# A change to a kernel

A Trainium2 kernel in raw Bass. Each change is traced through the code before it is run; then its result is given, and at the end why.

## The inputs

From the reference program:

~~~python
kernel_name = 'mk_hybrid_d2_jaxref_r8_d2ea3f'
~~~

The reference program's inputs, by name, type and shape:

~~~text
L0_attn_a_x: float32 [8, 256, 128]
L0_attn_a_W_dq: float32 [32, 128]
L0_attn_a_W_uq: float32 [128, 32]
L0_attn_a_W_dkv: float32 [32, 128]
L0_attn_a_W_uk: float32 [128, 32]
L0_attn_a_W_uv: float32 [128, 32]
L0_attn_a_W_o: float32 [128, 128]
L0_attn_b_Wq: float32 [128, 128]
L0_attn_b_bq: float32 [128]
L0_attn_b_Wk: float32 [128, 128]
L0_attn_b_bk: float32 [128]
L0_attn_b_Wv: float32 [128, 128]
L0_attn_b_bv: float32 [128]
L0_attn_b_Wf: float32 [16, 128]
L0_attn_b_bf: float32 [16]
L0_attn_b_Wo: float32 [128, 128]
L0_attn_b_bo: float32 [128]
L0_ffn_w_gate: float32 [352, 128]
L0_ffn_w_up: float32 [352, 128]
L0_ffn_w_down: float32 [128, 352]
L1_attn_a_lmlg: float32 [128]
L1_attn_a_theta: float32 [128]
L1_attn_a_last_conv_init: float32 [128]
L1_attn_b_w_qkv: float32 [128, 3072]
L1_attn_b_w_gate: float32 [128, 1024]
L1_attn_b_w_out: float32 [1024, 128]
L1_ffn_wqkv: float32 [2, 128, 1536]
L1_ffn_q_scale: float32 [2, 64]
L1_ffn_k_scale: float32 [2, 64]
L1_ffn_wo: float32 [2, 512, 128]
L1_ffn_ln_g: float32 [2, 128]
L1_ffn_ln_b: float32 [2, 128]
L1_ffn_w1: float32 [2, 128, 682]
L1_ffn_b1: float32 [2, 682]
L1_ffn_w2: float32 [2, 341, 128]
L1_ffn_b2: float32 [2, 128]
~~~

## The kernel

This version passes the check below. Parts that the changes do not touch are left out, as marked.

~~~python
from contextlib import ExitStack
import numpy as np
import concourse.bass as bass
from concourse import mybir
F32 = mybir.dt.float32
BF16 = mybir.dt.bfloat16
U32 = mybir.dt.uint32
ALU = mybir.AluOpType
ACT = mybir.ActivationFunctionType
AX = mybir.AxisListType
P = 128
NB = 8
NT = 2
T = NT * P
C = 128
EPS = 1e-5
TWO_PI_HI = 6.28125
TWO_PI_LO = 2 * np.pi - TWO_PI_HI
N_SETUP = 31 + 7 + 6
N_SETUP_THETA = 29
PI_DOWN = 3.1415925
NEG = -1e30
AH, AHD, KVL, QL = 16, 8, 32, 32
FI = 352
NCH = 3
FBL = 16
WBL = 3 * NCH * P // FBL
CQ = 3 * C + 16
FH, FHD = 8, 64
F_UNITS = 6
HID = 341
FCH = 114
FROWS = [FCH, FCH, HID - 2 * FCH]
LH, LHD = 16, 64
GROUPS = LH // 2
A_UNITS = 12
F_SCORE_BANKS, F_QK_BANKS = 2, (2, 3)
F_LAYOUT = []
for _l in range(2):
    F_LAYOUT += [(f"wqkv{_l}", 3 * FH * FHD), (f"wo{_l}", 4 * C), (f"w1_{_l}", 2 * HID), (f"w2_{_l}", 3 * C),
                 (f"ln_g{_l}", 1), (f"ln_b{_l}", 1), (f"b1_{_l}", 6), (f"b2_{_l}", C)]
G_LAYOUT = [("wqkvG", 3 * LH * LHD), ("wgG", LH * LHD), ("woG", 8 * C)]
def pack_views(tensor, layout):
    views, at = {}, 0
    for name, n in layout:
        views[name] = tensor[:, at:at + n]
        at += n
    return views
STAGES = 8
STAGED = ("attn_a", "forget", "win", "lin")
def attn_unit(u, groups):
    if u < groups:
        return 0, [u + groups * n for n in range(4)], P
    v = u - groups
    j, n = v % groups, v // groups
    return 1, [j + groups * (2 * n), j + groups * (2 * n + 1)], T
COUNTS = {
    "norm0": {"dve_chain": 5, "var_ready": 1, "rstd_ready": 1, "xh_ready": 1},
    "attn_a": {
        "dve_chain": 8, "var_ready": 1, "rstd_ready": 1, "xh_ready": 1,
        "stage_ready": 1, "xT_psum": 1, "xT_ready": 1, "misc_ready": 6, "misc_used": 6,
        "s_ready": A_UNITS, "max_ready": A_UNITS, "exp_ready": A_UNITS, "pt_ready": A_UNITS,
# ... lines 63 to 95 left out
PSUM_READ = {"norm0": [], "attn_a": ["exp_ready", "pt_copied", "misc_used", "o_used"],
# ... lines 97 to 101 left out
ANNOUNCES = {"mlp": "down_used", "win": "down_used"}
CREDITS = {"xT_ready": 1, "misc_used": 1, "exp_ready": 4, "pt_ready": 2, "pt_copied": 2,
           "pv_done": 2, "o_used": 1, "h_ready": 2, "down_used": 1, "hqT_psum": 1,
           "shift_done": 16, "f_ready": 3, "p_used": 4, "phi_done": 2, "lin_st": 2, "lin_av": 2, "lin_y": 2}
NAMES = sorted({n for c in COUNTS.values() for n in c})
class Val:
    def __init__(self, sems, plan, at_stage):
        self.sems, self.counts = sems, COUNTS[plan[at_stage]]
        self.base = {n: CREDITS.get(n, 0) + NB * sum(COUNTS[k].get(n, 0) for k in plan[:at_stage])
                     for n in NAMES}
    def at(self, name, i, k):
        assert self.base[name] + k > 0 or (isinstance(i, int) and i * self.counts[name] + self.base[name] + k > 0), (name, k)
        return i * self.counts.get(name, 0) + self.base[name] + k
    def before(self, name):
        return self.base[name]
class Chain:
    def __init__(self, eng, val, name, i):
        self.eng, self.val, self.name, self.i, self.n = eng, val, name, i, 0
    def mark(self, ins):
        self.n += 1
        ins.then_inc(self.val.sems[self.name], 1)
        return self.n
    def wait(self, n):
        self.eng.wait_ge(self.val.sems[self.name], self.val.at(self.name, self.i, n))
    def link(self, ins):
        self.wait(self.mark(ins))
    def close(self):
        want = self.val.counts.get(self.name, 0)
        assert self.n == want, (self.name, self.n, want)
def build(nc, x, out, consts, w, plan):
    with ExitStack() as ctx:
        def sb(name, shape, dt=F32):
            return ctx.enter_context(nc.sbuf_tensor(name, shape, dt))
        sems = {n: ctx.enter_context(nc.semaphore(n)) for n in NAMES}
        def sem(name):
            return ctx.enter_context(nc.semaphore(name))
        x_loaded, w_loaded, g_loaded, shift_started, out_stored = sem("x_loaded"), sem("w_loaded"), sem("g_loaded"), sem("shift_started"), sem("out_stored")
        setup_pe, setup_dve, setup_act, setup_pool = (sem("setup_pe"), sem("setup_dve"), sem("setup_act"), sem("setup_pool"))
        bank = [ctx.enter_context(nc.psum_tensor(f"bank{n}", [P, 512], F32)) for n in range(8)]
# ... lines 141 to 169 left out
        tmp |= carve("arena_history", [[("cK", [NB, NT, C]), ("cV", [NB, NT, C]), ("prod", [NB, NT * C])],
                                       [("packG", [w["packG"].shape[1]])]])
        X = sb("X", [P, NB, NT, C])
        XH = sb("XH", [P, NB, NT, C])
        stats = sb("stats", [P, NT, 6])
        mv = sb("mv", [P, NT, 2])
        var = sb("var", [P, NT])
        rstd = sb("rstd", [P, NT])
        hvar = sb("hvar", [P, NT])
        hrstd = sb("hrstd", [P, NT])
        scratch = sb("scratch", [P, 1])
        mhalf = sb("mhalf", [P, 32])
        xst = sb("xst", [P, NT, C])
        xT = sb("xT", [P, T])
        ident = sb("ident", [P, P])
        identb = sb("identb", [P, P], BF16)
        masks = tmp["masks"]
        maskb = sb("maskb", [P, 2, 512], BF16)
        blk = sb("blk", [P, AH])
        wuqT = sb("wuqT", [QL, C]); wdq = sb("wdq", [QL, C]); wuk = sb("wuk", [C, KVL])
        wdkvT4 = sb("wdkvT4", [C, 4, KVL]); wdkv = sb("wdkv", [KVL, C])
        wuv = sb("wuv", [C, KVL]); woTa = sb("woTa", [C, C])
        mT = sb("mT", [C, C]); kblk = sb("kblk", [C, AH, KVL]); qproj = sb("qproj", [C, AH * KVL])
        ve = sb("ve", [KVL, C]); vproj = sb("vproj", [C, C]); keff = sb("keff", [C, KVL])
        ckvZ = tmp["ckvZ"]
        qT = tmp["qT"]
        vaug = sb("vaug", [P, NT, AH, AHD + 1])
        nmax = sb("nmax", [P, A_UNITS, 4])
        prob = sb("prob", [P, 2, 512])
# ... lines 199 to 235 left out
        HS = sb("HS", [P, NB, NT, C // 2])
# ... lines 237 to 245 left out
        ST = tmp["ST"]; rG4 = sb("rG4", [P, GROUPS, 4])
# ... lines 247 to 265 left out
        def credit(eng, *names):
            for n in names:
                eng.sem_inc(sems[n], CREDITS[n])
# ... lines 269 to 297 left out
        def _(pool):
            pool.memset(wraw[:], 0.0).then_inc(setup_pool, 1)
            pool.memset(mhalf[:], -0.5).then_inc(setup_pool, 1)
            pool.memset(vaug[:], 1.0).then_inc(setup_pool, 1)
            pool.memset(hq[:], 0.0).then_inc(setup_pool, 1)
            pool.memset(ones1[:], 1.0).then_inc(setup_pool, 1)
            pool.memset(decay[:], 1.0).then_inc(setup_pool, 1)
            pool.memset(s_im[:], 0.0).then_inc(setup_pool, 1)
            pool.memset(HS[:], 0.0).then_inc(setup_pool, 1)
            pool.memset(hT[:], 0.0).then_inc(setup_pool, 1)
            pool.memset(vG[:], 1.0).then_inc(setup_pool, 1)
            pool.memset(ckvZ[:], 0.0).then_inc(setup_pool, 1)
            pool.wait_ge(setup_pool, 11)
            for n, kind in enumerate(plan):
                v = vals[n]
                if kind == "conv":
                    pool.wait_ge(setup_dve, N_SETUP)
                    pool.wait_ge(setup_act, 4)
                    pool.memset(keysZ[:], 0.0).then_inc(setup_pool, 1)
                if "lin" in plan[n + 1:n + 2]:
                    pool.wait_ge(sems["down_used"], v.before("down_used"))
                    pool.memset(keysZ[:, 4:8], 0.0).then_inc(setup_pool, 1)
                def rstd_of_batch(i):
                    pool.wait_ge(sems["var_ready"], v.at("var_ready", i, 1))
                    pool.tensor_tensor(rstd[:], var[:], mhalf[:, 0:NT], ALU.pow).then_inc(sems["rstd_ready"], 1)
                def stage_copy(i):
                    ready = ANNOUNCES.get(plan[n - 1], "xh_ready")
                    pool.wait_ge(sems[ready], vals[n - 1].at(ready, i, 1))
                    pool.wait_ge(sems["xT_ready"], v.at("xT_ready", i, 0))
                    pool.tensor_copy(xst[:], XH[:, i]).then_inc(sems["stage_ready"], 1)
                def rope_pool(i):
                    for t in range(NT):
                        pool.wait_ge(sems["rope_ready"], v.at("rope_ready", i, t + 1))
                        pool.tensor_tensor(t1[:, t], t1[:, t], t2[:, t], ALU.add).then_inc(sems["rope_sum"], 1)
                        pool.wait_ge(sems["ssq_ready"], v.at("ssq_ready", i, t + 1))
                        pool.tensor_tensor(inv[:, t, :, 0], ssq[:, t, :, 0], mhalf[:, 0:16], ALU.pow).then_inc(sems["inv_ready"], 1)
                with pool.Fori(0, NB) as i:
                    if kind in STAGED:
                        stage_copy(i)
                    if kind == "win":
                        rope_pool(i)
                    if kind.startswith("mlp"):
                        pool.wait_ge(sems["hvar_ready"], v.at("hvar_ready", i, 1))
                        pool.tensor_tensor(hrstd[:], hvar[:], mhalf[:, 0:NT], ALU.pow).then_inc(sems["hrstd_ready"], 1)
                    if kind not in ("win", "mlp"):
                        rstd_of_batch(i)
        @block.vector
        def _(dve):
            def settle():
                dve.memset(scratch[:], 0.0)
            def normalise(v, i, ch):
# ... lines 349 to 358 left out
                dve.tensor_scalar(XH[:, i, 1], X[:, i, 1], mv[:, 1, 0:1], rstd[:, 1:2], ALU.subtract,
                                  ALU.mult).then_inc(sems["xh_ready"], 1)
            def attn_max(v, i, u, heads, keys, out_, banks):
                dve.wait_ge(sems["s_ready"], v.at("s_ready", i, u + 1))
                dve.tensor_reduce(out_[:, u, 0:heads], bank[u % banks][:].rearrange("p (h k) -> p h k", k=keys),
                                  AX.X, ALU.max, negate=True).then_inc(sems["max_ready"], 1)
            def attn_copy(v, i, u):
                dve.wait_ge(sems["pt_ready"], v.at("pt_ready", i, u + 1))
                dve.wait_ge(sems["pv_done"], v.at("pv_done", i, u - 1))
                dve.tensor_copy(probT[:, u % 2], bank[4 + u % 2][:]).then_inc(sems["pt_copied"], 1)
            def attn_a(v, i):
                ch = Chain(dve, v, "dve_chain", i)
                for s in range(A_UNITS + 2):
                    if s < A_UNITS:
                        _, heads, keys = attn_unit(s, 4)
                        attn_max(v, i, s, len(heads), keys, nmax, 4)
                    if s >= 2:
                        attn_copy(v, i, s - 2)
                dve.wait_ge(sems["pv_done"], v.at("pv_done", i, A_UNITS))
                o = bank[7][:, 0:NT * AH * 9].rearrange("p (t h d) -> p t h d", t=NT, d=9)
                ch.link(dve.reciprocal(rden[:], o[:, :, :, 8:9]))
                y = yA[:].rearrange("p t (h d) -> p t h d", d=8)
                ch.mark(dve.tensor_tensor(y[:, 0], o[:, 0, :, 0:8], rden[:, 0].broadcast_to([P, AH, 8]), ALU.mult))
                dve.tensor_tensor(y[:, 1], o[:, 1, :, 0:8], rden[:, 1].broadcast_to([P, AH, 8]), ALU.mult).then_inc(sems["o_used"], 1)
                dve.wait_ge(sems["o_used"], v.at("o_used", i, 1))
                ch.link(dve.tensor_tensor(X[:, i], X[:, i], yA[:], ALU.add))
                normalise(v, i, ch)
                ch.close()
            def quantise(dsts, src, nb, link):
                def blocks(a):
                    return a.rearrange("p (n k) -> p n k", k=FBL)
# ... lines 390 to 407 left out
            def residual(v, i, ch, src):
                dve.wait_ge(sems["down_ready"], v.at("down_ready", i, 1))
                dve.tensor_tensor(X[:, i].rearrange("p t c -> p (t c)"), X[:, i].rearrange("p t c -> p (t c)"),
                                  src, ALU.add).then_inc(sems["down_used"], 1)
                dve.wait_ge(sems["down_used"], v.at("down_used", i, 1))
                normalise(v, i, ch)
            def ffn4_x(v, i, vin):
                ch = Chain(dve, v, "quant_chain", i)
                dve.wait_ge(sems["xh_ready"], vin.at("xh_ready", i, 1))
                dve.wait_ge(sems["xT_ready"], v.at("xT_ready", i, 0))
                quantise([xq[:].rearrange("p (n k) -> p n k", k=FBL)], XH[:, i].rearrange("p t c -> p (t c)"),
                         NT * C // FBL, ch.link).then_inc(sems["xq_ready"], 1)
                ch.close()
            def ffn4_h(v, i, ch):
                for t in range(NT):
                    dve.wait_ge(sems["silu_ready"], v.at("silu_ready", i, t + 1))
                    dve.tensor_tensor(h[:, t], silu[:, t], bank[2 * t + 1][:, 0:FI], ALU.mult).then_inc(sems["h_ready"], 1)
                dve.wait_ge(sems["h_ready"], v.at("h_ready", i, NT))
                dve.wait_ge(sems["hqT_psum"], v.at("hqT_psum", i, 0))
                quantise([hq[:, t, 0:FI].rearrange("p (n k) -> p n k", k=FBL) for t in range(NT)],
                         h[:].rearrange("p t f -> p (t f)"), NT * FI // FBL, ch.link).then_inc(sems["hq_ready"], 1)
# ... lines 429 to 472 left out
            def rope_part(v, i, l, t, m):
                if m == 0:
                    dve.wait_ge(sems["sq_ready"], v.at("sq_ready", i, t + 1))
                def heads(a):
                    return a.rearrange("p (h d) -> p h d", d=FHD)
                a, cols = heads(bank[F_QK_BANKS[m]][:]), slice(512 * m, 512 * m + 512)
# ... lines 479 to 485 left out
            def norms(v, i, t, ch):
                ch.link(dve.tensor_reduce(ssq[:, t], sq[:, t].rearrange("p (h d) -> p h d", d=FHD), AX.X, ALU.add))
                dve.tensor_scalar(ssq[:, t], ssq[:, t], 1e-24, None, ALU.max).then_inc(sems["ssq_ready"], 1)
            def scaled(v, i, t):
                dve.wait_ge(sems["inv_ready"], v.at("inv_ready", i, t + 1))
                dve.wait_ge(sems["rope_sum"], v.at("rope_sum", i, t + 1))
                dve.tensor_tensor(qk[:, t].rearrange("p (h d) -> p h d", d=FHD), t1[:, t].rearrange("p (h d) -> p h d", d=FHD),
                                  inv[:, t].broadcast_to([P, 16, FHD]), ALU.mult).then_inc(sems["qk_ready"], 1)
            def win_first(v, l):
                sch = Chain(dve, v, "ssq_chain", 0)
                for t in range(NT):
                    rope_part(v, 0, l, t, 0)
                    rope_part(v, 0, l, t, 1)
                    norms(v, 0, t, sch)
                for t in range(NT):
                    scaled(v, 0, t)
                sch.close()
# ... lines 503 to 534 left out
            def mlp(v, i, l, vin, last):
                ch = Chain(dve, v, "dve_chain", i)
                dve.wait_ge(sems["shift_done"], vin.at("shift_done", i, 32))
                dve.wait_ge(sems["down_used"], vin.at("down_used", i, 1))
                settle()
                for t in range(NT):
                    ch.mark(dve.bn_stats(stats2[:, t, 0], XH[:, i, t, 0:64]))
                    ch.mark(dve.bn_stats(stats2[:, t, 1], HS[:, i, t]))
                ch.wait(ch.n)
                settle()
                for t in range(NT):
                    ch.mark(dve.bn_aggr(mv[:, t], stats2[:, t].rearrange("p a b -> p (a b)")))
                ch.wait(ch.n)
                dve.tensor_scalar(hvar[:], mv[:, :, 1], EPS, None, ALU.add).then_inc(sems["hvar_ready"], 1)
                dve.wait_ge(sems["hrstd_ready"], v.at("hrstd_ready", i, 1))
                dve.wait_ge(sems["xT_ready"], v.at("xT_ready", i, 0))
                for t in range(NT):
                    ch.mark(dve.tensor_scalar(hn[:, t, 0:64], XH[:, i, t, 0:64], mv[:, t, 0:1], hrstd[:, t:t + 1], ALU.subtract, ALU.mult))
                    ins = dve.tensor_scalar(hn[:, t, 64:128], HS[:, i, t], mv[:, t, 0:1], hrstd[:, t:t + 1], ALU.subtract, ALU.mult)
                    if t == 0:
                        ch.mark(ins)
                ins.then_inc(sems["hn_ready"], 1)
                for c in range(NCH):
                    n = FROWS[c]
                    dve.wait_ge(sems["gelu_ready"], v.at("gelu_ready", i, c + 1))
                    dve.scalar_tensor_tensor(ff[0:n, c], bank[c][0:n, 0:T], b1s[0:n, l, c:c + 1], gl[0:n, c], ALU.add,
                                             ALU.mult).then_inc(sems["f_ready"], 1)
                dve.wait_ge(sems["down_ready"], v.at("down_ready", i, 1))
                dve.tensor_tensor(XH[:, i].rearrange("p t c -> p (t c)"), XH[:, i].rearrange("p t c -> p (t c)"),
                                  bank[3][:, 0:T], ALU.add).then_inc(sems["down_used"], 1)
                if last:
                    dve.wait_ge(sems["down_used"], v.at("down_used", i, 1))
                    ch.link(dve.tensor_tensor(X[:, i], X[:, i], XH[:, i], ALU.add))
                    normalise(v, i, ch)
                ch.close()
            def lin(v, i):
# ... lines 571 to 602 left out
                ch.close()
            dve.wait_ge(w_loaded, 16 * len(weight_loads))
            dve.tensor_copy(identb[:], ident[:]).then_inc(setup_dve, 1)
            dve.tensor_copy(maskb[:], masks[:]).then_inc(setup_dve, 1)
            dve.wait_ge(setup_pe, 1)
            dve.tensor_copy(mT[:], bank[0][:, 0:C]).then_inc(setup_dve, 1)
# ... lines 609 to 613 left out
            dve.wait_ge(setup_pe, 3)
            dve.tensor_scalar(qproj[:], bank[2][:], float(AHD) ** -0.5, None, ALU.mult).then_inc(setup_dve, 1)
            dve.wait_ge(setup_pe, 4)
            dve.tensor_copy(ve[:], bank[3][0:KVL, 0:C]).then_inc(setup_dve, 1)
# ... lines 618 to 620 left out
            def slink(ins):
                slink.n += 1
                ins.then_inc(setup_dve, 1)
                dve.wait_ge(setup_dve, slink.n)
# ... lines 625 to 660 left out
                    def ffn4_batch(i, last):
                        ch = Chain(dve, v, "dve_chain", i)
                        ffn4_h(v, i, ch)
                        if not last:
                            ffn4_x(v, i + 1, vin)
                        residual(v, i, ch, bank[7][:, 0:T])
                        ch.close()
# ... lines 668 to 697 left out
                        ch.close()
                    if kind == "attn_a":
                        attn_a(v, i)
        @block.scalar
        def _(act):
            credit(act, "xT_ready", "misc_used", "exp_ready")
            def take(v, i, k, dst, src):
                act.wait_ge(sems["misc_ready"], v.at("misc_ready", i, k))
                act.activation(dst, src, ACT.Copy).then_inc(sems["misc_used"], 1)
            def take_xT(v, i, src):
                act.wait_ge(sems["xT_psum"], v.at("xT_psum", i, 1))
                act.activation(xT[:], src[:, 0:T], ACT.Copy).then_inc(sems["xT_ready"], 1)
            def attn_a(v, i):
                take_xT(v, i, bank[6])
                act.wait_ge(sems["misc_ready"], v.at("misc_ready", i, 1))
                for j in range(4):
                    rows_ = slice(KVL * j, KVL * j + KVL)
                    ins = act.activation(ckvZ[rows_, j], bank[7][rows_, 0:T], ACT.Copy)
                ins.then_inc(sems["misc_used"], 1)
                for g in range(4):
                    take(v, i, 2 + g, qT[:, g], bank[6 + g % 2][:, 0:T])
                take(v, i, 6, vaug[:, :, :, 0:8], bank[6][:, 0:NT * C].rearrange("p (t h d) -> p t h d", t=NT, d=8))
                for u in range(A_UNITS):
                    _, heads, keys = attn_unit(u, 4)
                    act.wait_ge(sems["max_ready"], v.at("max_ready", i, u + 1))
                    act.wait_ge(sems["pt_ready"], v.at("pt_ready", i, u - 1))
                    for n in range(len(heads)):
                        ins = act.activation(prob[:, u % 2, n * keys:(n + 1) * keys],
                                             bank[u % 4][:, n * keys:(n + 1) * keys], ACT.Exp, bias=nmax[:, u, n:n + 1])
                    ins.then_inc(sems["exp_ready"], 1)
            def ffn4(v, i):
                take_xT(v, i, bank[4])
                for t in range(NT):
                    act.wait_ge(sems["gu_ready"], v.at("gu_ready", i, t + 1))
                    act.activation(silu[:, t], bank[2 * t][:, 0:FI], ACT.Silu).then_inc(sems["silu_ready"], 1)
                for t in range(NT):
                    act.wait_ge(sems["hqT_psum"], v.at("hqT_psum", i, t + 1))
                    act.activation(hqT[:, t].rearrange("p n c -> p (n c)"), bank[5 + t][:, 0:NCH * P],
                                   ACT.Copy).then_inc(sems["hqT_ready"], 1)
            def forget_act(v, s):
                take_xT(v, s, bank[6])
                for t in range(NT):
                    act.wait_ge(sems["c_proj"], v.at("c_proj", s, t + 1))
                    if s:
                        act.wait_ge(sems["c_y"], v.at("c_y", s, 0))
                    act.activation(cE[:, t], bank[t][:, 0:2 * C], ACT.Exp)
                    act.activation(cR[:, t], bank[t][:, 0:2 * C], ACT.Relu)
                    act.activation(cV[:, s, t], bank[t][:, 2 * C:3 * C], ACT.Copy)
                    act.activation(cEf[:, t], bank[t][:, 3 * C:CQ], ACT.Exp, scale=-1.0).then_inc(sems["c_act"], 1)
                act.wait_ge(sems["yT_psum"], v.at("yT_psum", s, 1))
                act.activation(yT[:], bank[2][:, 0:T], ACT.Copy).then_inc(sems["yT_ready"], 1)
            def shifted(v, i):
                act.wait_ge(sems["xT_psum"], v.at("xT_psum", i, 1))
                act.activation(hT[0:64, :], bank[2][0:64, 0:T], ACT.Copy)
                act.activation(hT[64:128, 1:T], bank[2][64:128, 0:T - 1], ACT.Copy).then_inc(sems["xT_ready"], 1)
            def squares(v, i, t):
                act.wait_ge(sems["qk_psum"], v.at("qk_psum", i, t + 1))
                for m in range(2):
                    ins = act.activation(sq[:, t, 512 * m:512 * m + 512], bank[F_QK_BANKS[m]][:], ACT.Square)
                ins.then_inc(sems["sq_ready"], 1)
            def take_qkT(v, i, t):
                act.wait_ge(sems["qkT_psum"], v.at("qkT_psum", i, t + 1))
                act.activation(qTF[:, :, t * P:(t + 1) * P], bank[2 * t][:].rearrange("p (h c) -> p h c", c=P), ACT.Copy)
                for j in range(2):
                    rows_ = slice(64 * j, 64 * j + 64)
                    ins = act.activation(keysZ[rows_, 0:4, j, t * P:(t + 1) * P],
                                         bank[2 * t + 1][rows_].rearrange("p (h c) -> p h c", c=P), ACT.Copy)
                ins.then_inc(sems["qkT_ready"], 1)
            def take_values(v, i):
                for t in range(NT):
                    act.wait_ge(sems["v_psum"], v.at("v_psum", i, t + 1))
                    act.activation(vF[:, t], bank[4 + t][:], ACT.Copy).then_inc(sems["v_ready"], 1)
            def win_first(v):
                shifted(v, 0)
                for t in range(NT):
                    squares(v, 0, t)
                take_qkT(v, 0, 0)
                take_values(v, 0)
                take_qkT(v, 0, 1)
            def win(v, i, more):
                n = i + 1
                if more:
                    shifted(v, n)
                for u in range(F_UNITS):
# ... lines 782 to 784 left out
                    for m, hh in enumerate(heads):
                        ins = act.activation(prob[:, u % 2, m * keys:(m + 1) * keys],
                                             bank[u % F_SCORE_BANKS][:, m * keys:(m + 1) * keys],
                                             ACT.Exp, bias=nmaxF[:, u, m:m + 1], accum_out=denF[:, t, hh])
                    ins.then_inc(sems["exp_ready"], 1)
                    if more and u in (0, 3):
                        squares(v, n, u // 3)
                if more:
                    take_qkT(v, n, 0)
                    take_values(v, n)
                for t in range(NT):
                    act.wait_ge(sems["yT_psum"], v.at("yT_psum", i, t + 1))
                    act.activation(yTF[:, t].rearrange("p c k -> p (c k)"), bank[6 + t][:], ACT.Copy).then_inc(sems["yT_ready"], 1)
                if more:
                    take_qkT(v, n, 1)
            def mlp(v, i, l):
                take_xT(v, i, bank[4])
                for c in range(NCH):
                    n = FROWS[c]
                    act.wait_ge(sems["ag_ready"], v.at("ag_ready", i, c + 1))
                    act.activation(gl[0:n, c], bank[c][0:n, T:2 * T], ACT.Gelu, bias=b1s[0:n, l, 3 + c:4 + c]).then_inc(sems["gelu_ready"], 1)
            def lin(v, i):
                take_xT(v, i, bank[6])
                for n in range(16):
                    b = bank[n % 4]
                    act.wait_ge(sems["p_ready"], v.at("p_ready", i, n + 1))
                    if n < 8:
                        act.wait_ge(sems["phi_done"], v.at("phi_done", i, n - 1))
                        act.activation(eG[:, n % 2], b[:], ACT.Exp)
# ... lines 814 to 821 left out
                for b in range(4):
                    act.wait_ge(sems["yT_psum"], v.at("yT_psum", i, b + 1))
                    act.activation(yTG[:, b // 2, 4 * (b % 2):4 * (b % 2) + 4], bank[b][:].rearrange("p (c k) -> p c k", k=P),
                                   ACT.Copy).then_inc(sems["yT_ready"], 1)
            credit(act, "p_used")
            act.wait_ge(setup_pool, 11)
            act.wait_ge(w_loaded, 16 * len(weight_loads))
            act.activation(lg[:], lg[:], ACT.Exp).then_inc(setup_act, 1)
            act.wait_ge(setup_act, 1)
            act.activation(gam[:], lg[:], ACT.Exp, scale=-1.0).then_inc(setup_act, 1)
            act.wait_ge(setup_dve, N_SETUP_THETA)
            act.activation(sn[:], rr[:], ACT.Sin).then_inc(setup_act, 1)
            act.activation(cs[:], aa[:], ACT.Sin).then_inc(setup_act, 1)
            for n, kind in enumerate(plan):
                v = vals[n]
                if kind == "attn_a":
                    with act.Fori(0, NB) as i:
                        attn_a(v, i)
                if kind == "ffn4":
                    with act.Fori(0, NB) as i:
                        ffn4(v, i)
                if kind == "forget":
                    for s in range(NB):
                        forget_act(v, s)
                if kind == "win":
                    act.wait_ge(setup_pool, 12)
                    win_first(v)
                    with act.Fori(0, NB - 1) as i:
                        win(v, i, True)
                    win(v, NB - 1, False)
# ... lines 852 to 858 left out
        def _(pe):
            pe.wait_ge(w_loaded, 16 * len(weight_loads))
            pe.matmul(bank[0][:, 0:C], wuqT[:], wdq[:], start=True, stop=True).then_inc(setup_pe, 1)
            pe.wait_ge(setup_dve, 3)
# ... lines 863 to 881 left out
            credit(pe, "pt_ready", "pv_done", "hqT_psum", "lin_av")
            def attention(v, i, units, groups, banks, mask, scores, values, between=None):
                for s in range(units + 3):
                    if s < units:
                        t, heads, keys = attn_unit(s, groups)
                        pe.wait_ge(sems["exp_ready"], v.at("exp_ready", i, s + 1 - banks))
                        pe.matmul(bank[s % banks][:], identb[:], mask[:, t], start=True, stop=True)
                        for n, h in enumerate(heads):
                            q, k = scores(h, t, keys)
                            ins = pe.matmul(bank[s % banks][:, n * keys:(n + 1) * keys], q, k, start=False, stop=True,
                                            skip_group_check=True)
                        ins.then_inc(sems["s_ready"], 1)
                    if between:
                        between(s)
                    if 2 <= s < units + 2:
                        u = s - 2
                        pe.wait_ge(sems["exp_ready"], v.at("exp_ready", i, u + 1))
                        pe.wait_ge(sems["pt_copied"], v.at("pt_copied", i, u - 1))
                        for n in range(4):
                            ins = pe.transpose(bank[4 + u % 2][:, n * P:(n + 1) * P], prob[:, u % 2, n * P:(n + 1) * P], ident[:])
                        ins.then_inc(sems["pt_ready"], 1)
                    if s >= 3:
                        u = s - 3
                        t, heads, keys = attn_unit(u, groups)
                        pe.wait_ge(sems["pt_copied"], v.at("pt_copied", i, u + 1))
                        for n in range(4):
                            h, kt = heads[n * P // keys], n % (keys // P)
                            o, val, first = values(h, t, kt, u, n)
                            ins = pe.matmul(o, probT[:, u % 2, n * P:(n + 1) * P], val, start=first,
                                            stop=(kt == keys // P - 1), skip_group_check=True)
                        ins.then_inc(sems["pv_done"], 1)
            def project_qk(v, i, l, t):
                if t == 0:
                    pe.wait_ge(sems["xT_ready"], v.at("xT_ready", i, 1))
                else:
                    pe.wait_ge(sems["rope_ready"], v.at("rope_ready", i, 1))
                    pe.wait_ge(sems["sq_ready"], v.at("sq_ready", i, 1))
                for m in range(2):
                    ins = pe.matmul(bank[F_QK_BANKS[m]][:], hT[:, t * P:(t + 1) * P], f_at[f"wqkv{l}"][:, 512 * m:512 * m + 512],
                                    start=True, stop=True)
                ins.then_inc(sems["qk_psum"], 1)
            def transpose_qk(v, i, t):
                pe.wait_ge(sems["qk_ready"], v.at("qk_ready", i, t + 1))
                for c in range(8):
                    ins = pe.transpose(bank[2 * t + c // 4][:, (c % 4) * P:(c % 4 + 1) * P], qk[:, t, c * P:(c + 1) * P], ident[:])
                ins.then_inc(sems["qkT_psum"], 1)
            def project_values(l):
                for t in range(NT):
                    pe.matmul(bank[4 + t][:], hT[:, t * P:(t + 1) * P], f_at[f"wqkv{l}"][:, 1024:1536],
                              start=True, stop=True).then_inc(sems["v_psum"], 1)
            def win_first(v, l):
                transpose_x(v, 0, bank[2])
                for t in range(NT):
                    project_qk(v, 0, l, t)
                transpose_qk(v, 0, 0)
                project_values(l)
                transpose_qk(v, 0, 1)
            def win(v, i, l, more):
                n = i + 1
                pe.wait_ge(sems["qkT_ready"], v.at("qkT_ready", i, NT))
                pe.wait_ge(sems["v_ready"], v.at("v_ready", i, NT))
                def scores(h, t, keys):
                    return qTF[:, h // 2, t * P:(t + 1) * P], keysZ[:, h // 2, h % 2, 0:keys]
                def values(h, t, kt, u, n):
                    return bank[6 + t][:, h * FHD:(h + 1) * FHD], vF[:, kt, h * FHD:(h + 1) * FHD], u in (0, 2) and n == 0
                def between(s):
                    if more and s == 0:
                        transpose_x(v, n, bank[2])
                    if more and s in (1, 4):
                        project_qk(v, n, l, s // 4)
                    if s == 3:
                        pe.wait_ge(sems["down_used"], v.at("down_used", i, 0))
# ... lines 954 to 970 left out
            def mlp(v, i, l):
                pe.wait_ge(sems["hn_ready"], v.at("hn_ready", i, 1))
                pe.transpose(bank[4][:, 0:P], hn[:, 0], ident[:])
                pe.transpose(bank[4][:, P:T], hn[:, 1], ident[:]).then_inc(sems["xT_psum"], 1)
                pe.wait_ge(sems["xT_ready"], v.at("xT_ready", i, 1))
                for c in range(NCH):
                    n = FROWS[c]
                    pe.wait_ge(sems["f_ready"], v.at("f_ready", i, c - 2))
                    for m in range(2):
                        lo = HID * m + FCH * c
                        ins = pe.matmul(bank[c][0:n, m * T:(m + 1) * T], w1s[:, l, lo:lo + n], xT[:], start=True, stop=True)
                    ins.then_inc(sems["ag_ready"], 1)
                pe.wait_ge(sems["down_used"], v.at("down_used", i, 0))
                pe.wait_ge(sems["f_ready"], v.at("f_ready", i, NCH))
                for t in range(NT):
                    pe.matmul(bank[3][:, t * P:(t + 1) * P], ones1[:], f_at[f"b2_{l}"][0:1, :], start=True, stop=False)
                    for c in range(NCH):
                        n = FROWS[c]
                        ins = pe.matmul(bank[3][:, t * P:(t + 1) * P], ff[0:n, c, t * P:(t + 1) * P],
                                        f_at[f"w2_{l}"][0:n, c * C:(c + 1) * C], start=False, stop=(c == NCH - 1))
                ins.then_inc(sems["down_ready"], 1)
# ... lines 992 to 1040 left out
            def ffn4(v, i):
                pe.wait_ge(sems["xq_ready"], v.at("xq_ready", i, 1))
                pe.transpose(bank[4][:, 0:P], xq[:, 0:P], ident[:])
                pe.transpose(bank[4][:, P:T], xq[:, P:T], ident[:]).then_inc(sems["xT_psum"], 1)
                pe.wait_ge(sems["xT_ready"], v.at("xT_ready", i, 1))
                for t in range(NT):
                    pe.wait_ge(sems["h_ready"], v.at("h_ready", i, t - 1))
                    for m in range(2):
                        ins = pe.matmul(bank[2 * t + m][:, 0:FI], xT[:, t * P:(t + 1) * P], wguT[:, m, 0:FI], start=True, stop=True)
                    ins.then_inc(sems["gu_ready"], 1)
                pe.wait_ge(sems["hq_ready"], v.at("hq_ready", i, 1))
                for t in range(NT):
                    for n in range(NCH):
                        ins = pe.transpose(bank[5 + t][:, n * P:(n + 1) * P], hq[:, t, n * P:(n + 1) * P], ident[:])
                    ins.then_inc(sems["hqT_psum"], 1)
                pe.wait_ge(sems["down_used"], v.at("down_used", i, 0))
                for t in range(NT):
                    pe.wait_ge(sems["hqT_ready"], v.at("hqT_ready", i, t + 1))
                    for n in range(NCH):
                        ins = pe.matmul(bank[7][:, t * P:(t + 1) * P], hqT[:, t, n], wdT[:, n],
                                        start=(n == 0), stop=(n == NCH - 1))
                ins.then_inc(sems["down_ready"], 1)
            def forget_pe(v, s):
# ... lines 1064 to 1066 left out
                for t in range(NT):
                    pe.matmul(bank[t][:, 0:CQ], ones1[:], biasC[:], start=True, stop=False)
                    pe.matmul(bank[t][:, 0:CQ], xT[:, t * P:(t + 1) * P], wC[:], start=False, stop=True).then_inc(sems["c_proj"], 1)
                pe.wait_ge(sems["c_y"], v.at("c_y", s, 1))
                for t in range(NT):
                    ins = pe.transpose(bank[2][:, t * P:(t + 1) * P], yC[:, t], ident[:])
                ins.then_inc(sems["yT_psum"], 1)
                pe.wait_ge(sems["yT_ready"], v.at("yT_ready", s, 1))
                pe.wait_ge(sems["down_used"], v.at("down_used", s, 0))
                for t in range(NT):
                    pe.matmul(bank[3][:, t * P:(t + 1) * P], ones1[:], bo[:], start=True, stop=False)
                    ins = pe.matmul(bank[3][:, t * P:(t + 1) * P], yT[:, t * P:(t + 1) * P], woTb[:], start=False, stop=True)
                ins.then_inc(sems["down_ready"], 1)
            def taken(v, i, k):
                pe.wait_ge(sems["misc_used"], v.at("misc_used", i, k))
            def transpose_x(v, i, dst):
                pe.wait_ge(sems["stage_ready"], v.at("stage_ready", i, 1))
                pe.transpose(dst[:, 0:P], xst[:, 0], ident[:])
                pe.transpose(dst[:, P:T], xst[:, 1], ident[:]).then_inc(sems["xT_psum"], 1)
            def transpose_stage(v, i, dst):
                transpose_x(v, i, dst)
                pe.wait_ge(sems["xT_ready"], v.at("xT_ready", i, 1))
            def attn_a(v, i):
                taken(v, i, 0)
                transpose_stage(v, i, bank[6])
                pe.wait_ge(sems["o_used"], v.at("o_used", i, 0))
                pe.matmul(bank[7][:, 0:T], wdkvT4[:].rearrange("p j l -> p (j l)"), xT[:], start=True, stop=True).then_inc(sems["misc_ready"], 1)
                for g in range(4):
                    if g > 0:
                        taken(v, i, g)
                    ins = pe.matmul(bank[6 + g % 2][:, 0:T], qproj[:, g * P:(g + 1) * P], xT[:], start=True, stop=True)
                    ins.then_inc(sems["misc_ready"], 1)
                taken(v, i, 4)
                for t in range(NT):
                    ins = pe.matmul(bank[6][:, t * C:(t + 1) * C], xT[:, t * P:(t + 1) * P], vproj[:], start=True, stop=True)
                ins.then_inc(sems["misc_ready"], 1)
                taken(v, i, 6)
                def scores(h, t, keys):
                    return qT[:, h // 4, t * P:(t + 1) * P], ckvZ[:, h % 4, 0:keys]
                def values(h, t, kt, u, n):
                    o = (t * AH + h) * 9
                    return bank[7][:, o:o + 9], vaug[:, kt, h], u == 0 and n == 0
                attention(v, i, A_UNITS, 4, 4, maskb, scores, values)
            for n, kind in enumerate(plan):
                v = vals[n]
                for name in PSUM_READ[plan[n - 1]] if n else ():
                    pe.wait_ge(sems[name], v.before(name))
                if kind == "attn_a":
                    with pe.Fori(0, NB) as i:
                        attn_a(v, i)
                if kind == "ffn4":
                    with pe.Fori(0, NB) as i:
                        ffn4(v, i)
                if kind == "forget":
                    for s in range(NB):
                        forget_pe(v, s)
                if kind == "win":
                    win_first(v, layer[n])
                    with pe.Fori(0, NB - 1) as i:
                        win(v, i, layer[n], True)
                    win(v, NB - 1, layer[n], False)
                if kind.startswith("mlp"):
# ... lines 1129 to 1134 left out
def tile_tokens(a):
    return np.ascontiguousarray(a.reshape(NB, NT, P, C).transpose(2, 0, 1, 3))
def pack(layout, parts):
    out = np.zeros((P, sum(n for _, n in layout)), np.float32)
    at = 0
    for name, n in layout:
        a = parts[name]
        assert a.shape[1] == n, (name, a.shape, n)
        out[:a.shape[0], at:at + n] = a
        at += n
    return out
def chunk_rows(a, rows):
    n = -(-a.shape[0] // rows)
    out = np.zeros((n * rows, a.shape[1]), a.dtype)
    out[:a.shape[0]] = a
    return out.reshape(n, rows, -1).transpose(1, 0, 2).reshape(rows, -1)
def swap_halves(a):
    return np.concatenate([a[FHD // 2:], a[:FHD // 2]])
def constants():
# ... lines 1154 to 1156 left out
    m[:, 0] = np.tile(causal, (1, 4))
    m[:, 1] = np.tile(np.concatenate([np.zeros((P, P)), causal], 1), (1, 2))
# ... lines 1159 to 1162 left out
    mf = np.stack([np.tile(band0, (1, 4)), np.tile(band1, (1, 2))], 1)
# ... lines 1164 to 1176 left out
    more = {"masks_f": mf, "mask_g": mg, "rope": rope}
    return {k: a.astype(np.float32) for k, a in {**more, "ident": np.eye(P), "masks_a": m, "blk": blk}.items()}
def kernel(**inputs):
# ... lines 1180 to 1208 left out
    def give(name, array):
        array = np.ascontiguousarray(array)
        arrays["in_" + name] = array
        return nc.dram_tensor("in_" + name, array.shape, mybir.dt.from_np(array.dtype), kind="ExternalInput").ap()
# ... lines 1213 to 1215 left out
    out = nc.dram_tensor("out_0_dram", (P, NB, NT, C), F32, kind="ExternalOutput").ap()
# ... lines 1217 to 1221 left out
~~~

## The check

Each version is built for the chip and then run in the instruction-level simulator with its race detector on. The run must end, and the outputs must be finite and agree with the reference within bounds. A version can fail by a data race, a semaphore race, a deadlock, NaN or inf, wrong values, a read of memory that it has not written, or a refusal by the build. The simulator fills memory that was never written with NaN and refuses most reads of bytes that still belong to an earlier tile.

## Change 1, to the kernel above

~~~diff
--- before.py
+++ after.py
@@ -47,6 +47,7 @@
         at += n
     return views
 STAGES = 8
+AHEAD = ("attn_a",)
 STAGED = ("attn_a", "forget", "win", "lin")
 def attn_unit(u, groups):
     if u < groups:
@@ -179,6 +180,7 @@
         hrstd = sb("hrstd", [P, NT])
         scratch = sb("scratch", [P, 1])
         mhalf = sb("mhalf", [P, 32])
+        primer = sb("primer", [P, 1])
         xst = sb("xst", [P, NT, C])
         xT = sb("xT", [P, T])
         ident = sb("ident", [P, P])
@@ -331,6 +333,13 @@
                         pool.tensor_tensor(t1[:, t], t1[:, t], t2[:, t], ALU.add).then_inc(sems["rope_sum"], 1)
                         pool.wait_ge(sems["ssq_ready"], v.at("ssq_ready", i, t + 1))
                         pool.tensor_tensor(inv[:, t, :, 0], ssq[:, t, :, 0], mhalf[:, 0:16], ALU.pow).then_inc(sems["inv_ready"], 1)
+                if kind in AHEAD:
+                    stage_copy(0)
+                    with pool.Fori(0, NB - 1) as i:
+                        stage_copy(i + 1)
+                        rstd_of_batch(i)
+                    rstd_of_batch(NB - 1)
+                    continue
                 with pool.Fori(0, NB) as i:
                     if kind in STAGED:
                         stage_copy(i)
@@ -707,25 +716,43 @@
             def take_xT(v, i, src):
                 act.wait_ge(sems["xT_psum"], v.at("xT_psum", i, 1))
                 act.activation(xT[:], src[:, 0:T], ACT.Copy).then_inc(sems["xT_ready"], 1)
-            def attn_a(v, i):
-                take_xT(v, i, bank[6])
+            def take_keys(v, i):
                 act.wait_ge(sems["misc_ready"], v.at("misc_ready", i, 1))
                 for j in range(4):
                     rows_ = slice(KVL * j, KVL * j + KVL)
-                    ins = act.activation(ckvZ[rows_, j], bank[7][rows_, 0:T], ACT.Copy)
+                    ins = act.activation(ckvZ[rows_, j], bank[6][rows_, 0:T], ACT.Copy)
                 ins.then_inc(sems["misc_used"], 1)
+            def take_queries(v, i, g):
+                take(v, i, 2 + g, qT[:, g], bank[g][:, 0:T])
+            def take_attn_values(v, i):
+                take(v, i, 6, vaug[:, :, :, 0:8], bank[6][:, 0:NT * C].rearrange("p (t h d) -> p t h d", t=NT, d=8))
+            def attn_a_first(v):
+                take_xT(v, 0, bank[6])
+                take_keys(v, 0)
                 for g in range(4):
-                    take(v, i, 2 + g, qT[:, g], bank[6 + g % 2][:, 0:T])
-                take(v, i, 6, vaug[:, :, :, 0:8], bank[6][:, 0:NT * C].rearrange("p (t h d) -> p t h d", t=NT, d=8))
+                    take_queries(v, 0, g)
+                take_attn_values(v, 0)
+            def attn_a(v, i, more):
+                n = i + 1
                 for u in range(A_UNITS):
                     _, heads, keys = attn_unit(u, 4)
                     act.wait_ge(sems["max_ready"], v.at("max_ready", i, u + 1))
                     act.wait_ge(sems["pt_ready"], v.at("pt_ready", i, u - 1))
-                    for n in range(len(heads)):
-                        ins = act.activation(prob[:, u % 2, n * keys:(n + 1) * keys],
-                                             bank[u % 4][:, n * keys:(n + 1) * keys], ACT.Exp, bias=nmax[:, u, n:n + 1])
+                    for m in range(len(heads)):
+                        ins = act.activation(prob[:, u % 2, m * keys:(m + 1) * keys],
+                                             bank[u % 4][:, m * keys:(m + 1) * keys], ACT.Exp, bias=nmax[:, u, m:m + 1])
                     ins.then_inc(sems["exp_ready"], 1)
+                    if more and u == 5:
+                        take_xT(v, n, bank[6])
+                if more:
+                    take_keys(v, n)
+                    for g in range(4):
+                        take_queries(v, n, g)
+                    take_attn_values(v, n)
+            def prime(func):
+                act.activation(primer[:], mhalf[:, 0:1], func)
             def ffn4(v, i):
+                prime(ACT.Silu)
                 take_xT(v, i, bank[4])
                 for t in range(NT):
                     act.wait_ge(sems["gu_ready"], v.at("gu_ready", i, t + 1))
@@ -798,6 +825,7 @@
                 if more:
                     take_qkT(v, n, 1)
             def mlp(v, i, l):
+                prime(ACT.Gelu)
                 take_xT(v, i, bank[4])
                 for c in range(NCH):
                     n = FROWS[c]
@@ -835,8 +863,10 @@
             for n, kind in enumerate(plan):
                 v = vals[n]
                 if kind == "attn_a":
-                    with act.Fori(0, NB) as i:
-                        attn_a(v, i)
+                    attn_a_first(v)
+                    with act.Fori(0, NB - 1) as i:
+                        attn_a(v, i, True)
+                    attn_a(v, NB - 1, False)
                 if kind == "ffn4":
                     with act.Fori(0, NB) as i:
                         ffn4(v, i)
@@ -1077,8 +1107,6 @@
                     pe.matmul(bank[3][:, t * P:(t + 1) * P], ones1[:], bo[:], start=True, stop=False)
                     ins = pe.matmul(bank[3][:, t * P:(t + 1) * P], yT[:, t * P:(t + 1) * P], woTb[:], start=False, stop=True)
                 ins.then_inc(sems["down_ready"], 1)
-            def taken(v, i, k):
-                pe.wait_ge(sems["misc_used"], v.at("misc_used", i, k))
             def transpose_x(v, i, dst):
                 pe.wait_ge(sems["stage_ready"], v.at("stage_ready", i, 1))
                 pe.transpose(dst[:, 0:P], xst[:, 0], ident[:])
@@ -1086,34 +1114,55 @@
             def transpose_stage(v, i, dst):
                 transpose_x(v, i, dst)
                 pe.wait_ge(sems["xT_ready"], v.at("xT_ready", i, 1))
-            def attn_a(v, i):
-                taken(v, i, 0)
-                transpose_stage(v, i, bank[6])
-                pe.wait_ge(sems["o_used"], v.at("o_used", i, 0))
-                pe.matmul(bank[7][:, 0:T], wdkvT4[:].rearrange("p j l -> p (j l)"), xT[:], start=True, stop=True).then_inc(sems["misc_ready"], 1)
-                for g in range(4):
-                    if g > 0:
-                        taken(v, i, g)
-                    ins = pe.matmul(bank[6 + g % 2][:, 0:T], qproj[:, g * P:(g + 1) * P], xT[:], start=True, stop=True)
-                    ins.then_inc(sems["misc_ready"], 1)
-                taken(v, i, 4)
+            def project_keys():
+                pe.matmul(bank[6][:, 0:T], wdkvT4[:].rearrange("p j l -> p (j l)"), xT[:], start=True, stop=True).then_inc(sems["misc_ready"], 1)
+            def project_queries(g):
+                pe.matmul(bank[g][:, 0:T], qproj[:, g * P:(g + 1) * P], xT[:], start=True, stop=True).then_inc(sems["misc_ready"], 1)
+            def project_attn_values(v, i):
+                pe.wait_ge(sems["misc_used"], v.at("misc_used", i, 1))
                 for t in range(NT):
                     ins = pe.matmul(bank[6][:, t * C:(t + 1) * C], xT[:, t * P:(t + 1) * P], vproj[:], start=True, stop=True)
                 ins.then_inc(sems["misc_ready"], 1)
-                taken(v, i, 6)
+            def attn_a_first(v):
+                transpose_stage(v, 0, bank[6])
+                project_keys()
+                for g in range(4):
+                    project_queries(g)
+                project_attn_values(v, 0)
+            def attn_a(v, i, more):
+                n = i + 1
+                pe.wait_ge(sems["misc_used"], v.at("misc_used", i, 6))
                 def scores(h, t, keys):
                     return qT[:, h // 4, t * P:(t + 1) * P], ckvZ[:, h % 4, 0:keys]
-                def values(h, t, kt, u, n):
+                def values(h, t, kt, u, m):
                     o = (t * AH + h) * 9
-                    return bank[7][:, o:o + 9], vaug[:, kt, h], u == 0 and n == 0
-                attention(v, i, A_UNITS, 4, 4, maskb, scores, values)
+                    return bank[7][:, o:o + 9], vaug[:, kt, h], u == 0 and m == 0
+                def between(s):
+                    if s == 3:
+                        pe.wait_ge(sems["o_used"], v.at("o_used", i, 0))
+                    if more and s == 4:
+                        transpose_x(v, n, bank[6])
+                    if more and s == A_UNITS:
+                        pe.wait_ge(sems["xT_ready"], v.at("xT_ready", n, 1))
+                        project_keys()
+                        for g in range(2):
+                            pe.wait_ge(sems["exp_ready"], v.at("exp_ready", i, 9 + g))
+                            project_queries(g)
+                    if more and s == A_UNITS + 2:
+                        for g in range(2, 4):
+                            project_queries(g)
+                attention(v, i, A_UNITS, 4, 4, maskb, scores, values, between)
+                if more:
+                    project_attn_values(v, n)
             for n, kind in enumerate(plan):
                 v = vals[n]
                 for name in PSUM_READ[plan[n - 1]] if n else ():
                     pe.wait_ge(sems[name], v.before(name))
                 if kind == "attn_a":
-                    with pe.Fori(0, NB) as i:
-                        attn_a(v, i)
+                    attn_a_first(v)
+                    with pe.Fori(0, NB - 1) as i:
+                        attn_a(v, i, True)
+                    attn_a(v, NB - 1, False)
                 if kind == "ffn4":
                     with pe.Fori(0, NB) as i:
                         ffn4(v, i)
~~~

### Trace

1. Hunks in order.
   - `AHEAD` names attn_a, and `primer` is a new [P,1] SBUF tile.
   - Pool: for attn_a, `stage_copy(0)`, then seven trips of `stage_copy(i + 1)`, `rstd_of_batch(i)`, then `rstd_of_batch(NB - 1)` and `continue`.
   - ACT: keys are taken from bank 6 (was 7) and queries from banks 0..3 (was 6/7). `take_xT(v, n)` moves after u == 5, and the other takes for n follow the exps of i. `prime` is added to ffn4 and mlp. The loop becomes first, seven trips, last.
   - PE: `taken` is removed. `attn_a_first`, `between` and a trailing `project_attn_values(v, n)` replace the head of each batch.

2. Counts per stage. Keys 1 + queries 4 + values 1 = 6 `misc_ready`, and ACT gives 6 `misc_used`. The first part serves batch 0, trips i=0..6 serve 1..7, and the last trip has `more` False: 8 × 6 = 48. `xT_psum`, `xT_ready` and `stage_ready` each make 1 + 7 = 8. `exp_ready` stays 12 per batch. All match the printed part of `COUNTS`.

3. Does `at` refuse a loop expression? Its assertion needs `base + k > 0`. For `xT_ready` with k=0 the base holds credit 1. The `exp_ready` k=9, 10 and `misc_used` k=1, 6 are positive, and `o_used` k=0 has credit 1. None trips it.

4. Removed waits. `taken(v,i,0)` and `taken(v,i,g)` guarded banks 6 and 7; `taken(v,i,4)` guarded bank 6; `taken(v,i,6)` survives as `misc_used` k=6 at the head of `attn_a`; `o_used` k=0 moved to s == 3. The following steps take each bank again.

5. Bank 6, trip i=0, n=1. At the head PE waits `misc_used` = 1+0+6 = 7, so `take_attn_values(0)` has read bank 6. At s=4 x(1) is transposed into bank 6. At s=12 PE waits `xT_ready(1,1)`, so ACT has read it, and keys(1) overwrite it. `project_attn_values(v,1)` waits `misc_used(1,1)` = 1+6+1 = 8, the first take of batch 1, which is the keys copy carrying its increment on the fourth row block. ACT is a strict FIFO according to the Trainium skill's TensorE text, so the earlier three blocks precede it. Each overwrite of bank 6 has its wait.

6. Banks 0..3. Queries(n,0) overwrite unit 8's scores in bank 0: `exp_ready(i, 9)` means exps 0..8 are done. Queries(n,1) need unit 9: count 10. Queries 2 and 3 come at s=14 with no wait of their own: is bank 3 still under exp 11? At s=13, u=11, PE already executed `pe.wait_ge(sems["exp_ready"], v.at("exp_ready", i, u + 1))` = 12. DVE's max reads precede too, because each exp waits `max_ready`. On the other side, unit 0 of batch n starts only after `misc_used(n,6)`, so all four query copies have left the banks.

7. Those banks in `attn_a_first` lack an `exp_ready` wait. Could an earlier reader remain? Between stages PE waits every name of `PSUM_READ[plan[n - 1]]`. After norm0 the list is empty, but `transpose_stage` waits `stage_ready`, which Pool posts after `xh_ready` from DVE. Printed setup PSUM reads are on DVE, ahead of that in its stream and their results (qproj, ve) are consumed upstream. Part of setup is left out, but the chain covers DVE's reads whichever they are.

8. Bank 7. It now holds only attention output. The first PV matmul is at s=3, u=0, after `between(3)`'s `o_used(i,0)` = 1+i, posted by DVE's second division of batch i-1. The reciprocal and the first division precede it on DVE. `u == 0 and m == 0` still starts the bank with start=True; the other outputs land on cleared bits and overwrite, as the PSUM rules of the Trainium skill say.

9. SBUF overwrites made early by ACT.
   - `xT`(n) is written after u=5 of i; its readers of batch i are query and value projections that precede transposing x(n) on PE, and `xT_psum(n)` follows them. The skill gives in-order matmul completion.
   - `ckvZ`(n) waits `misc_ready(n,1)`, posted at s=12 after the last scores at s=11.
   - `qT[:, g]` waits later counts, so the same holds.
   - `vaug`(n) waits the sixth count, posted after all PV of i (s=14).
   - `prob` and `nmax` are still governed by `pt_ready` and by scores(n) behind `misc_used(n,6)`.

10. Pool. Trip i: `stage_copy(i+1)` waits the previous stage's `xh_ready` of i+1 and `xT_ready(i+1,0)` = 1+i+1, meaning the xT of batch i has been copied, so `xst` is free. i=0: ACT's first part posts it. i=3: ACT posts xT(3) inside batch 2. i=6: xT(6) comes in batch 5, and XH[:,7] is staged. Is XH read after DVE renews it? Batch i+1's normalise waits `rstd_ready(i+1)`, behind this copy and behind a PE chain that consumed it. `rstd_of_batch(i)` reads `var` under the same wait as before.

11. Deadlock, trip i. PE at s=4 needs stage(n), which needs rstd(i-1) finished on Pool and xT(i), both from batch i-1. ACT at u=5 needs only PE's s=4. PE at s=12 needs exp 8 and 9. Exp 9 needs max 9 and `pt_ready` 8 (unit 7, PE s=9). Max 9 sits after DVE's copy of unit 6, needing transposes from s=8 and PV up to unit 4 from s=7. All lie before s=12. The trailing values projection needs keys taken, after exp 11, whose transposes wait (`pt_ready` 10) was met at s=11. DVE needs `pv_done` 12, posted before the trailing projection. At s=3, `o_used` of i-1 needs only PV of i-1. No cycle appears.

12. `prime`. `mhalf` is fully written by Pool, and ACT passed `act.wait_ge(setup_pool, 11)`. The operands are SBUF [P,1] fp32 with a function already used. `primer` is never read; between two of its writes ACT waits for PE's `gu_ready` or `ag_ready`, which PE posts only after its wait on ACT's `xT_ready`, a copy that follows the earlier write. Growth is 4 bytes per partition, perhaps padded to a small unit; the total cannot be formed.

13. Names. `taken` may be called in omitted PE lines, yet its semaphore is used only by attn_a's printed calls; nothing printed calls it afterwards. In Pool `continue` skips only the loop that attn_a replaced. Renaming inner `n` to `m` avoids shadowing n = i+1.

14. Weighing: no fault was met. The riskiest new access is queries 2 and 3 written into banks 2 and 3 at s=14, closed by the `exp_ready` wait for u=11 at s=13. The remaining doubt is in arenas and setup lines left out. The forecast is a pass.

Verdict before the run: it passes the check (chance of passing: 88 in 100).

### Result

The version passed the check.

## Why change 1 passed

A near version deadlocked:

~~~text
DeadlockException: Deadlock detected!
simulate(): machine quiescent with 12 timeline(s) still parked — deadlock:
  Core 0: DVE waits for PE, PE waits for PL, PL waits for DVE.
  The program has branches, so an instruction said to be still to come may never run.
  Core 0: DVE is stuck at I-805 (EventSemaphore, just before kernel.py:369): pt_ready (Sem131) is 4 and must be >= 5. PE I-4404 (Matmult, kernel.py:923) adds 1 on each pass of its loop, and PE is stuck in that loop at I-4436; 71 more instructions would add to it.
[cut]
~~~

From that version to this one:

~~~diff
--- before.py
+++ after.py
@@ -48,4 +48,5 @@
     return views
 STAGES = 8
+AHEAD = ("attn_a",)
 STAGED = ("attn_a", "forget", "win", "lin")
 def attn_unit(u, groups):
@@ -333,4 +334,11 @@
                         pool.wait_ge(sems["ssq_ready"], v.at("ssq_ready", i, t + 1))
                         pool.tensor_tensor(inv[:, t, :, 0], ssq[:, t, :, 0], mhalf[:, 0:16], ALU.pow).then_inc(sems["inv_ready"], 1)
+                if kind in AHEAD:
+                    stage_copy(0)
+                    with pool.Fori(0, NB - 1) as i:
+                        stage_copy(i + 1)
+                        rstd_of_batch(i)
+                    rstd_of_batch(NB - 1)
+                    continue
                 with pool.Fori(0, NB) as i:
                     if kind in STAGED:
~~~

The place most likely to break was PE's new early request for the next batch. Inside batch i, `if more and s == 4:` calls `transpose_x(v, n, bank[6])`, which waits for `stage_ready` of batch i+1. Pool now meets it, because `stage_copy(i + 1)` stands before `rstd_of_batch(i)` in its loop.

The near version lacks only the `AHEAD` lines, so Pool ran `stage_copy(i)` and then `rstd_of_batch(i)`. The copy for batch 1 stood behind `rstd_of_batch(0)`, whose `var_ready` DVE posts only after the attention of batch 0. PE, blocked at s=4, could not finish that attention.

The message names this ring: "DVE waits for PE, PE waits for PL, PL waits for DVE". Its numbers fit. `pt_ready` is 4, the credit of 2 plus units 0 and 1. DVE's copy of unit 2 needs 2+3 = 5, and that transpose follows `between(4)`. The printed part of the message does not name the waits at which PE and Pool stand; likely they are `stage_ready` and `var_ready`.

The deciding point is the order of Pool's stream: a wait there holds back every copy behind it, so Pool's copy must precede a wait that depends on it.

On a chip. No chip run of this version is shown, and a pass in the simulator leaves that open.

The trace in hindsight. The forecast was right. Step 11 decided it, with step 10: "PE at s=4 needs stage(n), which needs rstd(i-1) finished on Pool and xT(i)", so the request rests only on earlier work.

One clause of step 11 is false: "ACT at u=5 needs only PE's s=4". Exp 5 also needs unit 5's maxima, whose scores come at s=5, and `pt_ready` count 4, whose last unit, 3, is transposed at s=5. Both come before s=12, so no cycle follows.

Step 7 rests partly on left-out lines (the plan, setup). Its "consumed upstream" is unsupported for `qproj`, whose only printed reader is `project_queries`, after the stage wait. Step 9 leaves the keys projection out of the readers of `xT`; it too precedes the transposes of x(n) on PE. Step 13 is false where it says that the semaphore of `taken` is used only by attn_a's printed calls: PE also waits on `misc_used` after the stage, through `PSUM_READ[plan[n - 1]]`, and that wait still fits because the count stays 6 per batch. Step 12 could not form the space total. The pass settles that doubt and the left-out setup lines for the check only.

To carry over. When one engine is made to ask for the next batch's data inside the current batch, check that the supplying engine's in-order stream issues that work before any wait that depends on the current batch's end.
